# A change to a kernel

A Trainium2 kernel in raw Bass. Each change is traced through the code before it is run; then its result is given, and at the end why.

## The inputs

The reference program's inputs, by name, type and shape:

~~~text
L0_attn_a_x: float32 [8, 256, 256]
L0_attn_a_q_a_w: float32 [192, 256]
L0_attn_a_q_b_w: float32 [2048, 192]
L0_attn_a_kv_a_w: float32 [128, 256]
L0_attn_a_kv_b_w: float32 [3072, 64]
L0_attn_a_o_w: float32 [256, 2048]
L0_attn_b_wq: float32 [256, 16, 128]
L0_attn_b_wk: float32 [256, 16, 128]
L0_attn_b_wv: float32 [256, 16, 128]
L0_attn_b_wo: float32 [16, 128, 256]
L0_ffn_Wg: float32 [8, 256, 256]
L0_ffn_Wu: float32 [8, 256, 256]
L0_ffn_Wd: float32 [8, 256, 256]
L0_ffn_Wr: float32 [256, 8]
L0_ffn_temperature: float32 [1]
~~~

## The kernel

This version passes the check below. Parts that the changes do not touch are left out, as marked.

~~~python
from contextlib import ExitStack
import concourse.bass as bass
from concourse import mybir
import numpy as np
ALU = mybir.AluOpType
ACT = mybir.ActivationFunctionType
AX = mybir.AxisListType.X
F32 = mybir.dt.float32
F32R = mybir.dt.float32r
P = 128
B, T, D = 8, 256, 256
N = B * T
NT = N // P
KD = D // P
G = 512
NG = N // G
TG = G // P
BG = G // T
H = 16
HP = H // 2
QR, KVR, ROT, NOPE, VD = 192, 64, 64, 64, 128
E, F = 8, 256
EPS = 1e-5
GOLDEN_CENTER = 1.0 / np.e
GOLDEN_LOWER = 0.5 - np.log(4.0 / 3.0)
LOGIT_LOWER = float(np.log(GOLDEN_LOWER / (1.0 - GOLDEN_LOWER)))
A_PASS, A_K, A_ROT, A_V, A_O = 0, 256, 320, 576, 704
A_COLS = 1216
C_COSA, C_SINA, C_COSB, C_SINB, C_IDENT, C_MASK = 0, 256, 512, 768, 1024, 1152
C_COLS = 1408
S_QA, S_KVA, S_WR = 0, 256, 384
S_COLS = 392
class Core:
    pass
def norm_signals(nc, ctx, c, name):
    sem = lambda n: ctx.enter_context(nc.semaphore(f"{name}_{n}"))
    v = Core()
    v.moments, v.meanvar, v.shifted, v.rstd, v.normed = c.moments, c.meanvar, c.shifted, c.rstd, c.normed
    v.stats_done, v.var_done, v.rstd_done = sem("stats_done"), sem("var_done"), sem("rstd_done")
    v.normed_done, v.turned, v.hi_done, v.lo_done = sem("normed_done"), sem("turned"), sem("hi_done"), sem("lo_done")
    return v
def norm_stats(nc, c, v, dve, s):
    for i in range(TG):
        nc.vector.bn_stats(v.moments[:, i, :], c.x[:, s * TG + i, :]).then_inc(v.stats_done, 1)
    dve.wait_ge(v.stats_done, (2 * s + 1) * TG)
    for i in range(TG):
        nc.vector.bn_aggr(v.meanvar[:, s % 2, i, :], v.moments[:, i, :]).then_inc(v.stats_done, 1)
    dve.wait_ge(v.stats_done, (2 * s + 2) * TG)
    nc.vector.tensor_scalar(v.shifted[:, s % 2], v.meanvar[:, s % 2, :, 1], EPS, None, ALU.add).then_inc(v.var_done, 1)
def norm_rstd(nc, c, v, pool, s):
    pool.wait_ge(v.var_done, s + 1)
    nc.gpsimd.tensor_tensor(v.rstd[:, s % 2], v.shifted[:, s % 2], c.minus_half[:], ALU.pow).then_inc(v.rstd_done, 1)
def norm_rows(nc, c, v, dve, s):
    dve.wait_ge(v.rstd_done, s + 1)
    after(dve, v.turned, KD * s)
    for i in range(TG):
        ins = nc.vector.tensor_scalar(v.normed[:, i, :], c.x[:, s * TG + i, :], v.meanvar[:, s % 2, i, 0:1], v.rstd[:, s % 2, i:i + 1], ALU.subtract, ALU.mult)
    ins.then_inc(v.normed_done, 1)
def norm_turn(nc, c, v, pe, s, banks):
    pe.wait_ge(v.normed_done, s + 1)
    after(pe, v.lo_done, KD * s)
    for k in range(KD):
        for i in range(TG):
            ins = nc.tensor.transpose(banks[k][:, i * P:(i + 1) * P], v.normed[:, i, k * P:(k + 1) * P], c.ident)
        ins.then_inc(v.turned, 1)
def norm_hi(nc, c, v, act, s, banks):
    for k in range(KD):
        act.wait_ge(v.turned, KD * s + k + 1)
        nc.scalar.copy(c.xh[:, k, s * G:(s + 1) * G], banks[k]).then_inc(v.hi_done, 1)
def norm_lo(nc, c, v, dve, s, banks):
    for k in range(KD):
        dve.wait_ge(v.hi_done, KD * s + k + 1)
        g = slice(s * G, (s + 1) * G)
        nc.vector.tensor_tensor(c.xl[:, k, g], banks[k], c.xh[:, k, g].bitcast(F32), ALU.subtract).then_inc(v.lo_done, 1)
def matmul3(nc, out, left, right, start, stop):
    (lh, ll), (rh, rl) = left, right
    nc.tensor.matmul(out, ll, rh, start=start, stop=False)
    nc.tensor.matmul(out, lh, rl, start=False, stop=False)
    return nc.tensor.matmul(out, lh, rh, start=False, stop=stop)
def opening(nc, c, name, a, x, const, small, temperature, order, weights, stage, stage_in):
    with ExitStack() as ctx:
        sem = lambda n: ctx.enter_context(nc.semaphore(f"{name}_{n}"))
        sb = lambda n, s, d=F32: ctx.enter_context(nc.sbuf_tensor(f"{name}_{n}", s, d))
        small_in = sb("small_in", [P, KD, S_COLS])
        swapped = sb("swapped", [P, 2, G])
        x_in = [sem(f"x_in_{s}") for s in range(NG)]
        const_in, small_read, others_in, small_hi, small_lo = sem("const_in"), sem("small_read"), sem("others_in"), sem("small_hi"), sem("small_lo")
        half_set, wr_zero = sem("half_set"), sem("wr_zero")
        q1_ready, q2_ready, keys_ready = sem("q1_ready"), sem("q2_ready"), sem("keys_ready")
        q1_hi, q1_lo, q2_hi, q2_lo = sem("q1_hi"), sem("q1_lo"), sem("q2_hi"), sem("q2_lo")
        rope_read, swap_done, sin_done, rotated = sem("rope_read"), sem("swap_done"), sem("sin_done"), sem("rotated")
        keys_hi, keys_lo, turned, values_done = sem("keys_hi"), sem("keys_lo"), sem("turned"), sem("values_done")
        fold_ready, fold_hi = sem("fold_ready"), sem("fold_hi")
        norm, norm_banks = norm_signals(nc, ctx, c, "norm1"), [c.ps[:, 0, :], c.ps[:, 1, :]]
        Q1, Q2 = c.ps[:, 2, :], c.ps[:, 3, :]
        KEYS = lambda s: c.ps[:, 4 + s % 2, :]
        TURNED = lambda s: c.ps[:, 6 + s % 2, 0:TG * KVR]
        slot = lambda s: slice(s * G, (s + 1) * G)
        block = ctx.enter_context(nc.Block())
        @block.sync
        def _(sp):
            tiles = lambda s: slice(s * TG, (s + 1) * TG)
            rows = x.rearrange("(t p) d -> p t d", p=P)
            sp.dma_start(c.x[:, tiles(0), :], rows[:, tiles(0), :]).then_inc(x_in[0], 16)
            sp.dma_start(c.const[:], const).then_inc(const_in, 16)
            sp.dma_start(c.x[:, tiles(1), :], rows[:, tiles(1), :]).then_inc(x_in[1], 16)
            sp.dma_start(small_in[:], small).then_inc(small_read, 16)
            for s in range(2, NG):
                sp.dma_start(c.x[:, tiles(s), :], rows[:, tiles(s), :]).then_inc(x_in[s], 16)
            sp.dma_start(c.order[:], order.to_broadcast([P, E])).then_inc(others_in, 16)
            sp.dma_start(c.temperature[:], temperature.to_broadcast([P, 1])).then_inc(others_in, 16)
            sp.dma_start(stage[:], weights[0]).then_inc(stage_in, 16)
        @block.tensor
        def _(pe):
            def turn_rows(s):
                if s == 0:
                    pe.wait_ge(const_in, 16)
                norm_turn(nc, c, norm, pe, s, norm_banks)
            def project(s, parts):
                pe.wait_ge(norm.lo_done, KD * (s + 1))
                if s == 0:
                    pe.wait_ge(small_lo, 1)
                for m, out, read, count, ready in ((0, Q1, q1_lo, s, q1_ready), (1, Q2, q2_lo, s, q2_ready), (2, KEYS(s), swap_done, s - 1, keys_ready))[parts]:
                    after(pe, read, count)
                    col = slice(m * P, (m + 1) * P)
                    for k in range(KD):
                        ins = matmul3(nc, out, (c.sh[:, k, col], c.sl[:, k, col]), (c.xh[:, k, slot(s)], c.xl[:, k, slot(s)]), k == 0, k == KD - 1)
                    ins.then_inc(ready, 1)
            def turn_keys(s):
                pe.wait_ge(rope_read, s + 1)
                after(pe, values_done, s - 1)
                for i in range(TG):
                    t = s * TG + i
                    ins = nc.tensor.transpose(TURNED(s)[:, i * KVR:(i + 1) * KVR], a.keys[0:KVR, t * P:(t + 1) * P], c.ident[0:KVR, 0:KVR])
                ins.then_inc(turned, 1)
            turn_rows(0)
            project(0, slice(0, 2))
            turn_rows(1)
            project(0, slice(2, 3))
            for s in range(1, NG):
                if s + 1 < NG:
                    turn_rows(s + 1)
                project(s, slice(0, 3))
                turn_keys(s - 1)
            pe.wait_ge(stage_in, 16)
            pe.wait_ge(q2_lo, NG)
            for h, bank in ((0, Q1), (1, Q2)):
                fold_product(nc, bank, stage, h).then_inc(fold_ready, 1)
            turn_keys(NG - 1)
        @block.scalar
        def _(act):
            def split_small():
                act.wait_ge(small_read, 16)
                act.wait_ge(wr_zero, 1)
                nc.scalar.copy(c.sh[:], small_in[:, :, 0:S_WR])
                nc.scalar.copy(c.wr[:, :, 0:E], small_in[:, :, S_WR:S_WR + E]).then_inc(small_hi, 1)
            def queries(s):
                act.wait_ge(q1_ready, s + 1)
                nc.scalar.copy(a.q1h[:, slot(s)], Q1).then_inc(q1_hi, 1)
                act.wait_ge(q2_ready, s + 1)
                nc.scalar.copy(a.q2[:, slot(s)], Q2).then_inc(q2_hi, 1)
                act.wait_ge(rope_read, s + 1)
                after(act, rotated, s - 1)
                swap_a(nc, KEYS(s), swapped[:, s % 2, :]).then_inc(swap_done, 1)
            def keys_values(s):
                act.wait_ge(rotated, s + 1)
                nc.scalar.copy(in_fours(a.kh[:, slot(s)]), every_fourth(a.keys[:, slot(s)])).then_inc(keys_hi, 1)
                act.wait_ge(turned, s + 1)
                nc.scalar.copy(a.values[:, s * TG:(s + 1) * TG, :], TURNED(s).rearrange("p (t d) -> p t d", d=KVR)).then_inc(values_done, 1)
            norm_hi(nc, c, norm, act, 0, norm_banks)
            split_small()
            for s in range(NG):
                if s + 1 < NG:
                    norm_hi(nc, c, norm, act, s + 1, norm_banks)
                queries(s)
                if s >= 1:
                    keys_values(s - 1)
            for h, bank in ((0, Q1), (1, Q2)):
                act.wait_ge(fold_ready, h + 1)
                fold_upper(nc, bank, stage, a.wh[:, 0], h).then_inc(fold_hi, 1)
            keys_values(NG - 1)
        @block.vector
        def _(dve):
            def stats(s):
                dve.wait_ge(x_in[s], 16)
                norm_stats(nc, c, norm, dve, s)
            def split_small():
                dve.wait_ge(small_hi, 1)
                nc.vector.tensor_tensor(c.sl[:], small_in[:, :, 0:S_WR], c.sh[:].bitcast(F32), ALU.subtract)
                nc.vector.tensor_tensor(c.wr[:, :, E:2 * E], small_in[:, :, S_WR:S_WR + E], c.wr[:, :, 0:E].bitcast(F32), ALU.subtract).then_inc(small_lo, 1)
            def queries(s):
                dve.wait_ge(q1_hi, s + 1)
                nc.vector.tensor_tensor(a.q1l[:, slot(s)], Q1, a.q1h[:, slot(s)].bitcast(F32), ALU.subtract).then_inc(q1_lo, 1)
                dve.wait_ge(q2_hi, s + 1)
                nc.vector.tensor_tensor(a.q2[64:128, slot(s)], Q2[64:128], a.q2[64:128, slot(s)].bitcast(F32), ALU.subtract).then_inc(q2_lo, 1)
                dve.wait_ge(keys_ready, s + 1)
                times_table(nc.vector, c, a.keys[:, slot(s)], KEYS(s), ALL_ROWS, C_COSA).then_inc(rope_read, 1)
            nc.vector.memset(c.minus_half[:], -0.5).then_inc(half_set, 1)
            nc.vector.memset(c.wr[:].bitcast(F32), 0.0).then_inc(wr_zero, 1)
            stats(0)
            norm_rows(nc, c, norm, dve, 0)
            stats(1)
            norm_lo(nc, c, norm, dve, 0, norm_banks)
            split_small()
            norm_rows(nc, c, norm, dve, 1)
            for s in range(NG):
                if s + 2 < NG:
                    stats(s + 2)
                if s + 1 < NG:
                    norm_lo(nc, c, norm, dve, s + 1, norm_banks)
                if s + 2 < NG:
                    norm_rows(nc, c, norm, dve, s + 2)
                queries(s)
            dve.wait_ge(others_in, 32)
            nc.vector.reciprocal(c.inv_temperature[:], c.temperature[:])
            for h, bank in ((0, Q1), (1, Q2)):
                dve.wait_ge(fold_hi, h + 1)
                fold_lower(nc, bank, stage, a.wh[:, 0], a.wl[:, 0], h)
            dve.wait_ge(keys_hi, NG)
            keys_lo_parts(nc.vector, c, a, slot(NG - 1))
        @block.gpsimd
        def _(pool):
            def rotate(s):
                pool.wait_ge(swap_done, s + 1)
                after(pool, keys_lo, s - 1)
                rows = swapped[64:128, s % 2, :]
                times_table(nc.gpsimd, c, rows, rows, ROT_ROWS, C_SINA).then_inc(sin_done, 1)
                pool.wait_ge(sin_done, s + 1)
                pool.wait_ge(rope_read, s + 1)
                nc.gpsimd.tensor_tensor(a.keys[64:128, slot(s)], a.keys[64:128, slot(s)], swapped[64:128, s % 2, :], ALU.add).then_inc(rotated, 1)
            pool.wait_ge(half_set, 1)
            norm_rstd(nc, c, norm, pool, 0)
            norm_rstd(nc, c, norm, pool, 1)
            for s in range(NG):
                if s + 2 < NG:
                    norm_rstd(nc, c, norm, pool, s + 2)
                    pool.wait_ge(norm.rstd_done, s + 3)
                rotate(s)
                pool.wait_ge(rotated, s + 1)
                if s >= 1:
                    pool.wait_ge(keys_hi, s)
                    keys_lo_parts(nc.gpsimd, c, a, slot(s - 1)).then_inc(keys_lo, 1)
def every_fourth(keys):
    return keys.rearrange("p (t i b) -> p t b i", i=32, b=4)
def in_fours(keys):
    return keys.rearrange("p (t b i) -> p t b i", i=32, b=4)
def keys_lo_parts(engine, c, a, slot):
    return engine.tensor_tensor(in_fours(a.kl[:, slot]), every_fourth(a.keys[:, slot]), in_fours(a.kh[:, slot].bitcast(F32)), ALU.subtract)
def fold_product(nc, bank, stage, h):
    r = slice(64 * h, 64 * h + 64)
    for m in range(2):
        ins = nc.tensor.matmul(bank[:, m * KVR:(m + 1) * KVR], stage[r, A_PASS + m * P:A_PASS + (m + 1) * P], stage[r, A_K:A_K + KVR], start=True, stop=True)
    return ins
def fold_parts(bank, stage, w, h):
    rot = stage[:, A_ROT:A_ROT + 4 * ROT].rearrange("p (m h d) -> p m h d", m=2, h=2)
    return ((w[:, :, h, 0:KVR], bank[:, 0:2 * KVR].rearrange("p (m d) -> p m d", m=2)), (w[:, :, h, KVR:P], rot[:, :, h]))
# ... lines 257 to 261 left out
    for (upper, source), (lower, _) in zip(fold_parts(bank, stage, wh, h), fold_parts(bank, stage, wl, h)):
        ins = nc.vector.tensor_tensor(lower, source, upper.bitcast(F32), ALU.subtract)
    return ins
def fetch(sp, ahead):
    for buffer, source, signal in ahead:
        sp.dma_start(buffer, source).then_inc(signal, 16)
ALL_ROWS, ROT_ROWS = slice(0, P), slice(64, P)
def by_batch(ap):
    return ap.rearrange("p (b t) -> p b t", t=T)
def table(c, rows, col):
    return c.const[rows, col:col + T].unsqueeze(1).to_broadcast([rows.stop - rows.start, BG, T])
def swap_a(nc, src, swapped):
    nc.scalar.copy(swapped[64:96], src[96:128])
    return nc.scalar.copy(swapped[96:128], src[64:96])
# ... lines 276 to 278 left out
def times_table(engine, c, out, src, rows, col):
    return engine.tensor_tensor(by_batch(out), by_batch(src), table(c, rows, col), ALU.mult)
def after(engine, semaphore, count):
    if not isinstance(count, int) or count > 0:
        engine.wait_ge(semaphore, count)
PAIRS = 4
def moved(it, s, j, by):
    at = PAIRS * s + j + by
    return it + at // (PAIRS * NG), at // PAIRS % NG, at % PAIRS
def attention_a(nc, c, name, a, weights, stage, stage_in, norm, ahead):
    SQ, LEAD, SLOTS = 32, 6, HP * NG
    LANDED = 4 * 16
    with ExitStack() as ctx:
        sem = lambda n: ctx.enter_context(nc.semaphore(f"{name}_{n}"))
        sb = lambda n, s, d=F32: ctx.enter_context(nc.sbuf_tensor(f"{name}_{n}", s, d))
# ... lines 294 to 312 left out
        S = lambda j: c.ps[:, j % 2, :]
        INVERSE = c.ps[:, 2, :]
        PROJ = lambda h: c.ps[:, 3 + h, :]
        MIX = c.ps[:, 5, :]
        OUT = lambda i: c.ps[:, 7 - i, :]
        FOLD = lambda it: OUT(1) if it == 1 else INVERSE
# ... lines 319 to 324 left out
        def fold_after(n):
            it, s = at(n)
            return it + 2 if s == NG - 1 and it + 2 < HP else None
        first_bank = lambda n, h: c.ps[:, (3 + h, 5 - 3 * h)[n], :] if n < 2 else PROJ(h)
        raw_of = lambda n, h: a.keys[:, h * G:(h + 1) * G] if n == 1 else raw[:, h, :]
        swapped_of = lambda n, h: a.keys[:, (2 + h) * G:(3 + h) * G] if n == 1 else swapped[:, h, :]
# ... lines 331 to 333 left out
        def _(sp):
            def load(it):
                sp.wait_ge(wo_ready, it)
                after(sp, fold_rest, it - 1)
                sp.dma_start(stage[:], weights[it]).then_inc(stage_in, 16)
            def move_squares(n):
                sp.wait_ge(squares_done, PAIRS * (n + 1))
                after(sp, pv_done, n - 1)
                for q in range(4):
                    sp.dma_start(probsT[n % 2][:, q].rearrange("p g j i -> p (g j i)"), squares[n % 2][q * SQ:(q + 1) * SQ].rearrange("p b g j i -> p b (g j i)")).then_inc(landed[n % 2], 16)
            load(1)
            for n in range(SLOTS):
                move_squares(n)
                it, s = at(n)
                if s == 2 and it + 2 < HP:
                    load(it + 2)
            sp.wait_ge(landed[0], LANDED * (SLOTS // 2))
            fetch(sp, ahead)
        @block.tensor
        def _(pe):
            def fold_query(it, n):
                pe.wait_ge(stage_in, 16 * (it + 1))
                after(pe, spread_done, n)
                fold_product(nc, FOLD(it)[:, 0:P], stage, 0).then_inc(fold_ready, 1)
                pe.wait_ge(fold_ready, 2 * it - 1)
                fold_product(nc, FOLD(it)[:, P:2 * P], stage, 1).then_inc(fold_ready, 1)
            def fold_output(it, bank):
                for h in range(2):
                    ins = nc.tensor.matmul(bank[64 * h:64 * h + 64, 0:D], stage[:, A_V + h * KVR:A_V + (h + 1) * KVR], stage[:, A_O + h * D:A_O + (h + 1) * D], start=True, stop=True)
                ins.then_inc(wo_ready, 1)
            def project(n, h):
                (it, s), half = at(n), n // NG % 2
                if s == 0:
                    after(pe, fold_lo, it)
                    after(pe, fold_rest, it)
                free = 0 if n < 2 else h + 1 if n == 2 else 2 * n + h - 1
                after(pe, rope_read, free)
                after(pe, swap_done, free)
                g = slice(s * G, (s + 1) * G)
                out = first_bank(n, h)
                nc.tensor.matmul(out, wl[:, half, 0, h, :], a.q1h[:, g], start=True, stop=False)
                nc.tensor.matmul(out, wh[:, half, 0, h, :], a.q1l[:, g], start=False, stop=False)
                nc.tensor.matmul(out, wl[:, half, 1, h, :], a.q2[:, g], start=False, stop=False)
                nc.tensor.matmul(out, wh[:, half, 1, h, :], a.q2[:, g], start=False, stop=False)
                nc.tensor.matmul(out, wh[:, half, 0, h, :], a.q1h[:, g], start=False, stop=True).then_inc(proj_ready, 1)
            def scores(it, s, j):
                g = pair_no(it, s, j)
                b, h = batch_head(j)
                if b == 0:
                    pe.wait_ge(q_lo, 2 * slot_no(it, s) + h + 1)
                after(pe, exp_done, g - 1)
                keys = slice(s * G + b * T, s * G + (b + 1) * T)
                for q in range(2):
                    rows = slice(b * T + q * P, b * T + (q + 1) * P)
                    ins = matmul3(nc, S(j)[:, q * T:(q + 1) * T], (qh[:, s % 2, h, rows], ql[:, s % 2, h, rows]), (a.kh[:, keys], a.kl[:, keys]), True, True)
                ins.then_inc(scores_ready, 1)
            def turn_inverse(n):
                it, s = at(n)
                pe.wait_ge(wide_done, n + 1)
                after(pe, spread_done, n)
                if fold_after(n):
                    pe.wait_ge(fold_lo, fold_after(n))
                if s == 1 and it + 1 < HP:
                    pe.wait_ge(wo_lo, it + 2)
                for t in range(TG):
                    ins = nc.tensor.transpose(INVERSE[:, t * P:(t + 1) * P], wide[:, t].rearrange("p h d -> p (h d)"), c.ident)
                ins.then_inc(inverse_ready, 1)
            def mix(n, b):
                it, s = at(n)
                if b == 0:
                    pe.wait_ge(landed[n % 2], LANDED * (n // 2 + 1))
                    after(pe, mixed_done, n)
                for k in range(2):
                    for h in range(2):
                        columns = probsT[n % 2][:, :, k::2, 2 * b + h, :].rearrange("p a q i -> p q a i")
                        ins = nc.tensor.matmul(MIX[64 * h:64 * h + 64, b * T:(b + 1) * T], a.values[:, s * TG + b * 2 + k, :], columns, start=(k == 0), stop=(k == 1))
                if b == 1:
                    ins.then_inc(pv_done, 1)
            def output(n, i, bank=None):
                (it, s), half = at(n), n // NG % 2
                if i == 0:
                    pe.wait_ge(mix_lo, n + 1)
                    if s == 0:
                        pe.wait_ge(wo_lo, it + 1)
                if bank is None:
                    bank = OUT(i)
                    after(pe, out_added, 2 * n + i - 1)
                else:
                    pe.wait_ge(exp_done, PAIRS * SLOTS)
                for t in range(2):
                    tok = slice((2 * i + t) * P, (2 * i + t + 1) * P)
                    ins = matmul3(nc, bank[:, t * D:(t + 1) * D], (mh[:, s % 2, tok], ml[:, s % 2, tok]), (woh[:, half, :], wol[:, half, :]), True, True)
                ins.then_inc(out_ready, 1)
            def step(n, j):
                it, s = at(n)
                if exists(n, j, LEAD):
                    scores(*pair_at(n, j, LEAD))
                if j < 2 and n + 3 < SLOTS:
                    project(n + 3, j)
                if j == 0 and n >= 2:
                    output(n - 2, 1)
                if j == 3 and n >= 1:
                    output(n - 1, 0)
                if j == 0 and fold_after(n):
                    fold_query(fold_after(n), n)
                if j == 0 and s == 1 and it + 1 < HP:
                    pe.wait_ge(spread_done, n)
                    fold_output(it + 1, INVERSE)
                if j == 2:
                    mix(n, 0)
                    mix(n, 1)
                    turn_inverse(n)
                if n == SLOTS - 1 and j == 0:
                    pe.wait_ge(rope_read, 2 * SLOTS)
                    pe.wait_ge(swap_done, 2 * SLOTS)
                    norm_turn(nc, c, norm, pe, 0, norm_banks)
            pe.wait_ge(stage_in, 16)
            fold_output(0, OUT(0))
            for n in range(2):
                for h in range(2):
                    project(n, h)
            for j in range(2):
                scores(0, 0, j)
            for h in range(2):
                project(2, h)
            for j in range(2, PAIRS):
                scores(0, 0, j)
            fold_query(1, 0)
            for j in range(LEAD - PAIRS):
                scores(0, 1, j)
            for n in range(SLOTS):
                for j in range(PAIRS):
                    step(n, j)
            output(SLOTS - 2, 1)
            norm_turn(nc, c, norm, pe, 1, norm_banks)
            output(SLOTS - 1, 0, S(0))
            output(SLOTS - 1, 1, S(1))
            norm_turn(nc, c, norm, pe, 2, norm_banks)
        @block.scalar
        def _(act):
            def fold_query(it):
                act.wait_ge(fold_ready, 2 * it)
                for h in range(2):
                    ins = fold_upper(nc, FOLD(it)[:, h * P:(h + 1) * P], stage, wh[:, it % 2], h)
                ins.then_inc(fold_hi, 1)
            def fold_output(it, bank):
                act.wait_ge(wo_ready, it + 1)
                nc.scalar.copy(woh[:, it % 2, :], bank[:, 0:D]).then_inc(wo_hi, 1)
            def swap(n, h):
                act.wait_ge(rope_read, 2 * n + h + 1)
                after(act, rotated, 0 if n == 1 else 2 * n + h - 1)
                swap_a(nc, first_bank(n, h), swapped_of(n, h)).then_inc(swap_done, 1)
            def queries_hi(n, h):
                act.wait_ge(rotated, 2 * n + h + 1)
                after(act, scores_ready, PAIRS * (n - 2) + h + 3)
                nc.scalar.copy(qh[:, n % 2, h, :], raw_of(n, h)).then_inc(q_hi, 1)
            def exps(it, s, j):
                n, (b, h) = slot_no(it, s), batch_head(j)
                act.wait_ge(maxed, pair_no(it, s, j) + 1)
                after(act, squares_done, pair_no(it, s, j) - PAIRS + 1)
                after(act, inv_done, n - 1)
                for q in range(2):
                    ins = nc.scalar.activation(probs[:, j, q, :], S(j)[:, q * T:(q + 1) * T], ACT.Exp, bias=negmax[:, j, q:q + 1], accum_out=total[:, s % 2, 2 * b + q, h:h + 1])
                ins.then_inc(exp_done, 1)
            def take_inverse(n):
                act.wait_ge(inverse_ready, n + 1)
                after(act, mixed_done, n)
                nc.scalar.copy(spread[:], INVERSE).then_inc(spread_done, 1)
            def mixed_hi(n):
                act.wait_ge(mixed_done, n + 1)
                after(act, out_ready, 2 * (n - 1))
                nc.scalar.copy(mh[:, n % 2, :], mixed[:]).then_inc(mix_hi, 1)
            def step(n, j):
                it, s = at(n)
                if j == 3:
                    take_inverse(n)
                if exists(n, j, LEAD):
                    exps(*pair_at(n, j, LEAD))
                if j == 0 and n >= 1:
                    mixed_hi(n - 1)
                if j < 2 and n + 3 < SLOTS:
                    swap(n + 3, j)
                if j == 1 and fold_after(n):
                    fold_query(fold_after(n))
                if j == 1 and s == 1 and it + 1 < HP:
                    fold_output(it + 1, INVERSE)
                if j >= 2 and n + 3 < SLOTS:
                    queries_hi(n + 3, j - 2)
                if n == SLOTS - 1 and j == 0:
                    norm_hi(nc, c, norm, act, 0, norm_banks)
            fold_output(0, OUT(0))
            swap(0, 0)
            swap(0, 1)
            swap(1, 0)
            queries_hi(0, 0)
            swap(1, 1)
            queries_hi(0, 1)
            queries_hi(1, 0)
            exps(0, 0, 0)
            queries_hi(1, 1)
            exps(0, 0, 1)
            swap(2, 0)
            swap(2, 1)
            exps(0, 0, 2)
            queries_hi(2, 0)
            exps(0, 0, 3)
            queries_hi(2, 1)
            fold_query(1)
            exps(0, 1, 0)
            exps(0, 1, 1)
            for n in range(SLOTS):
                for j in range(PAIRS):
# ... lines 546 to 550 left out
        def _(dve):
            def fold_query(it):
                dve.wait_ge(fold_hi, it)
                for h in range(2):
                    (upper, source), _ = fold_parts(FOLD(it)[:, h * P:(h + 1) * P], stage, wh[:, it % 2], h)
                    ins = nc.vector.tensor_tensor(wl[:, it % 2, :, h, 0:KVR], source, upper.bitcast(F32), ALU.subtract)
                ins.then_inc(fold_lo, 1)
# ... lines 558 to 572 left out
            def row_max(it, s, j):
                dve.wait_ge(scores_ready, pair_no(it, s, j) + 1)
                nc.vector.tensor_reduce(negmax[:, j, :], S(j).rearrange("p (q t) -> p q t", q=2), AX, ALU.max, negate=True).then_inc(maxed, 1)
            def turn_squares(it, s, j):
                n = slot_no(it, s)
# ... lines 578 to 596 left out
            def step(n, j):
                it, s = at(n)
                last = it == HP - 1
                if exists(n, j, LEAD):
                    row_max(*pair_at(n, j, LEAD))
                if j == 2 and fold_after(n):
                    fold_query(fold_after(n))
                if j == 2 and s == 1 and not last:
                    fold_output(it + 1, INVERSE)
                if exists(n, j, LEAD - 1):
                    turn_squares(*pair_at(n, j, LEAD - 1))
                if j == 0 and n >= 1:
                    normalise(n - 1)
                if j < 2 and n + 3 < SLOTS:
                    rope(n + 3, j)
                if j == 2 and n + 3 < SLOTS:
                    sines(n + 3, 1)
                if j in (1, 2) and n >= 2:
                    add_out(n - 2, j - 1)
                if j == 3 and n + 1 < SLOTS:
                    invert(n + 1)
                if last and s >= 2 and j == 2:
                    normalise_stats(s - 2)
                if last and s >= 2 and j == 3:
                    norm_rows(nc, c, norm, dve, s - 2)
                if last and s == 3 and j == 1:
                    norm_lo(nc, c, norm, dve, 0, norm_banks)
# ... lines 624 to 727 left out
PARTS_B = [slice(0, 2), slice(2, 3)]
def flat_b(w):
    return w.rearrange("p a k d -> p (a k d)")
def first_banks_b(c):
    return [c.ps[:, bank, :] for bank in (0, 1, 3, 2)]
def first_weights_b(nc, b):
    def upper(act):
# ... lines 735 to 749 left out
    for i, bank in enumerate(first_banks_b(c)):
# ... lines 751 to 754 left out
def attention_b(nc, c, name, b, w_qkv, w_out, stage, wo_stage, stage_in, wo_in, own_norm, norm, ahead):
    W, SQ, LEAD = T + P, 32, 7
    LANDED = 4 * 16
    with ExitStack() as ctx:
        sem = lambda n: ctx.enter_context(nc.semaphore(f"{name}_{n}"))
        sb = lambda n, s, d=F32: ctx.enter_context(nc.sbuf_tensor(f"{name}_{n}", s, d))
# ... lines 761 to 776 left out
        S = lambda j: c.ps[:, j % 2, :]
        PROJ = lambda i: c.ps[:, 3 + i % 2, :]
        VALUES = c.ps[:, 2, :]
        FIRST = first_banks_b(c)
        MIX = lambda h: c.ps[:, 5 + h, :]
        OUT = c.ps[:, 7, :]
        span = [slice(0, P), slice(P, W)]
        flat, parts = flat_b, PARTS_B
        LAST = (HP - 1, NG - 1, PAIRS - 1)
        ROPES = 4 * NG * HP
# ... lines 787 to 796 left out
        def _(sp):
            def move_squares(n):
                sp.wait_ge(squares_done, PAIRS * (n + 1))
                after(sp, pv_done, PAIRS * (n - 1))
                for a in range(4):
                    sp.dma_start(probsT[:, n % 2, a].rearrange("p k j i -> p (k j i)"), squares[a * SQ:(a + 1) * SQ, n % 2].rearrange("p b k j i -> p b (k j i)")).then_inc(landed[n % 2], 16)
            fetch(sp, ahead)
            for it in range(HP):
                for s in range(NG):
                    move_squares(slot_no(it, s))
                    if s == 0 and it + 1 < HP:
                        sp.wait_ge(w_lo, 2 * (it + 1))
                        sp.dma_start(stage[:], w_qkv[it + 1]).then_inc(stage_in, 16)
                    if s == 1 and it + 1 < HP:
                        sp.wait_ge(wo_lo, it + 1)
                        sp.dma_start(wo_stage[:], w_out[it + 1]).then_inc(wo_in, 16)
        @block.tensor
        def _(pe):
            def project(it, half, s, i):
                n = slot_no(it, s)
                if i == 0 and s == 0:
                    pe.wait_ge(w_lo, 2 * it + 1)
                pe.wait_ge(rope_read, 4 * n + i - 1)
                pe.wait_ge(swap_done, 4 * n + i - 1)
                col = slice((i // 2) * P, (i // 2) * P + P)
                g = slice(s * G, (s + 1) * G)
                for k in range(KD):
                    ins = matmul3(nc, PROJ(i), (wh[:, half, i % 2, k, col], wl[:, half, i % 2, k, col]), (c.xh[:, k, g], c.xl[:, k, g]), k == 0, k == KD - 1)
                ins.then_inc(proj_ready, 1)
            def project_values(it, half, s, i):
# ... lines 827 to 830 left out
                for t in range(2):
                    tok = slice(s * G + (2 * i + t) * P, s * G + (2 * i + t + 1) * P)
                    for k in range(KD):
                        ins = matmul3(nc, VALUES[:, t * 2 * P:(t + 1) * 2 * P], (c.xh[:, k, tok], c.xl[:, k, tok]), (wh[:, half, 2, k, :], wl[:, half, 2, k, :]), k == 0, k == KD - 1)
                ins.then_inc(vproj_ready, 1)
            def scores(it, s, j):
                g = pair_no(it, s, j)
                h, b = j // 2, j % 2
                if b == 0:
                    pe.wait_ge(rotated, 4 * slot_no(it, s) + 2 * h + 2)
                after(pe, maxed, g - 1)
                for q in range(2):
                    ins = nc.tensor.matmul(S(j)[:, span[q]], qk[:, s % 2, 2 * h, b * T + q * P:b * T + (q + 1) * P], qk[:, s % 2, 2 * h + 1, b * T:b * T + (q + 1) * P], start=True, stop=True)
                ins.then_inc(scores_ready, 1)
            def mix(it, s, j):
                n = slot_no(it, s)
                h, b = j // 2, j % 2
                if j == 0:
                    pe.wait_ge(landed[s % 2], LANDED * (2 * it + s // 2 + 1))
                    pe.wait_ge(values_done, 2 * n + 2)
                if b == 0:
                    after(pe, mix_lo, 2 * n + h - 1)
                out = MIX(h)[:, b * T:(b + 1) * T]
                v = lambda k: values[:, s % 2, 2 * b + k, h * P:(h + 1) * P]
                columns = lambda kinds: probsT[:, s % 2, :, kinds, j, :].rearrange("p a k i -> p k a i")
                nc.tensor.matmul(out, v(0), columns(slice(0, 2)), start=True, stop=False)
                nc.tensor.matmul(out[:, P:T], v(1), columns(slice(2, 3)), start=False, stop=True).then_inc(pv_done, 1)
            def output(it, half, s, t, bank=OUT, before=1):
                n = slot_no(it, s)
                if t == 0:
                    pe.wait_ge(mix_lo, 2 * n + 2)
                    if s == 0:
                        pe.wait_ge(wo_lo, it + 1)
                if bank is not OUT:
                    pe.wait_ge(exp_done, PAIRS * NG * HP)
                after(pe, out_added, TG * n + t + 1 - before)
                tok = slice(t * P, (t + 1) * P)
                for h in range(2):
                    ins = matmul3(nc, bank[:, h * D:(h + 1) * D], (mh[:, s % 2, h, tok], ml[:, s % 2, h, tok]), (woh[:, half, h, :], wol[:, half, h, :]), True, True)
                ins.then_inc(out_ready, 1)
            def step(it, half, s, j):
                first, last = is_first(it), is_last(it)
                if exists(it, s, j, LEAD):
                    scores(*moved(it, s, j, LEAD))
                if not (first and s == 0 and j == 0):
                    mix(*moved(it, s, j, -1))
                if j == 0 and not (last and s >= NG - 2):
                    for i in (2, 3):
                        project(*later(it, half, s, 2), i)
                if j == 1 and not (last and s == NG - 1):
                    project_values(*later(it, half, s, 1), 0)
                if j == 0 and not (first and s <= 1):
                    output(*later(it, half, s, -2), 3)
                if j >= 2 and not (first and s == 0):
                    output(*later(it, half, s, -1), j - 2)
                if j == 2 and not (last and s >= 1):
                    for i in (0, 1):
                        project(*later(it, half, s, 3), i)
                if j == 3 and not (last and s == NG - 1):
                    project_values(*later(it, half, s, 1), 1)
                if j == 3 and not (first and s == 0):
                    output(*later(it, half, s, -1), 2)
                if last and s == 3 and j == 0:
                    pe.wait_ge(swap_done, ROPES)
                    norm_turn(nc, c, norm, pe, 0, norm_banks)
            def head_pair(it, half):
                for s in range(NG):
                    for j in range(PAIRS):
                        step(it, half, s, j)
            norm_turn(nc, c, own_norm, pe, 2, own_banks)
            project(0, 0, 1, 0)
            project(0, 0, 1, 1)
            scores(0, 0, 0)
            scores(0, 0, 1)
            project(0, 0, 1, 2)
            project(0, 0, 1, 3)
            scores(0, 0, 2)
            scores(0, 0, 3)
            pe.wait_ge(swap_done, 4)
            project_values(0, 0, 0, 0)
            norm_turn(nc, c, own_norm, pe, 3, own_banks)
            pe.wait_ge(own_norm.lo_done, KD * (NG - 1))
            project(0, 0, 2, 0)
            project(0, 0, 2, 1)
            scores(0, 1, 0)
            scores(0, 1, 1)
            project_values(0, 0, 0, 1)
            scores(0, 1, 2)
            pe.wait_ge(own_norm.lo_done, KD * NG)
            for it in range(HP):
                head_pair(it, it % 2)
            mix(*LAST)
            output(HP - 1, 1, NG - 2, 3, S(0), 3)
            norm_turn(nc, c, norm, pe, 1, norm_banks)
            output(HP - 1, 1, NG - 1, 0, S(1), 3)
            output(HP - 1, 1, NG - 1, 1, OUT, 3)
            output(HP - 1, 1, NG - 1, 2, S(0), 3)
            output(HP - 1, 1, NG - 1, 3, S(1), 3)
            norm_turn(nc, c, norm, pe, 2, norm_banks)
        @block.scalar
        def _(act):
            def split_hi(it, half, part):
                act.wait_ge(stage_in, 16 * (it + 1))
                if part == 0:
                    after(act, proj_ready, 4 * NG * (it - 1))
                else:
                    after(act, vproj_ready, 2 * NG * (it - 1))
                nc.scalar.copy(flat(wh[:, half, parts[part]]), flat(stage[:, parts[part]])).then_inc(w_hi, 1)
            def split_wo(it, half):
                act.wait_ge(wo_in, 16 * (it + 1))
                after(act, out_ready, TG * NG * (it - 1))
                nc.scalar.copy(woh[:, half], wo_stage[:]).then_inc(wo_hi, 1)
            def swap(it, s, i):
                m = 4 * slot_no(it, s) + i
                act.wait_ge(rope_read, m + 1)
                after(act, rotated, m - 1)
                swap_b(nc, PROJ(i), swapped[:, i % 2, :]).then_inc(swap_done, 1)
            def exps(it, s, j):
                g = pair_no(it, s, j)
                act.wait_ge(maxed, g + 1)
                for q in range(2):
                    ins = nc.scalar.activation(probs[:, j, span[q]], probs[:, j, span[q]], ACT.Exp, scale=-1.0, bias=negmax[:, j, q:q + 1], accum_out=total[:, j, q:q + 1])
                ins.then_inc(exp_done, 1)
            def take_values(it, s, i):
                n = slot_no(it, s)
                act.wait_ge(vproj_ready, 2 * n + i + 1)
                after(act, pv_done, PAIRS * (n - 1))
                nc.scalar.copy(values[:, s % 2, 2 * i:2 * i + 2, :], VALUES.rearrange("p (t d) -> p t d", t=2)).then_inc(values_done, 1)
            def mixed_hi(it, s, h):
                n = slot_no(it, s)
                act.wait_ge(pv_done, PAIRS * n + 2 * h + 2)
                after(act, out_ready, TG * (n - 1))
                nc.scalar.copy(mh[:, s % 2, h, :], MIX(h)).then_inc(mix_hi, 1)
            def step(it, half, s, j):
                first, last = is_first(it), is_last(it)
                if exists(it, s, j, LEAD):
                    exps(*moved(it, s, j, LEAD))
                if s == 0 and j == 2 and not last:
                    split_hi(it + 1, 1 - half, 0)
                if s == 1 and j == 2 and not last:
                    split_hi(it + 1, 1 - half, 1)
                if s == 2 and j == 2 and not last:
                    split_wo(it + 1, 1 - half)
                if j == 0 and not (first and s == 0):
                    mixed_hi(*moved(it, s, 0, -PAIRS)[:2], 1)
                if j == 0 and not (last and s >= NG - 2):
                    swap(*moved(it, s, 0, 2 * PAIRS)[:2], 2)
                    swap(*moved(it, s, 0, 2 * PAIRS)[:2], 3)
                if j == 2:
                    mixed_hi(it, s, 0)
                if j in (1, 3) and not (last and s == NG - 1):
                    take_values(*moved(it, s, 0, PAIRS)[:2], j // 2)
                if j == 2 and not (last and s >= 1):
                    swap(*moved(it, s, 0, 3 * PAIRS)[:2], 0)
                    swap(*moved(it, s, 0, 3 * PAIRS)[:2], 1)
                if last and s == 3 and j == 0:
                    norm_hi(nc, c, norm, act, 0, norm_banks)
            def head_pair(it, half):
                for s in range(NG):
                    for j in range(PAIRS):
                        step(it, half, s, j)
            norm_hi(nc, c, own_norm, act, 2, own_banks)
            swap(0, 1, 0)
            swap(0, 1, 1)
            exps(0, 0, 0)
            exps(0, 0, 1)
            swap(0, 1, 2)
            swap(0, 1, 3)
            exps(0, 0, 2)
            exps(0, 0, 3)
            take_values(0, 0, 0)
            norm_hi(nc, c, own_norm, act, 3, own_banks)
            swap(0, 2, 0)
# ... lines 1004 to 1094 left out
            def head_pair(it):
                for s in range(NG):
                    for j in range(PAIRS):
                        step(it, s, j)
# ... lines 1099 to 1145 left out
        def _(pool):
            norm_rstd(nc, c, own_norm, pool, 2)
            norm_rstd(nc, c, own_norm, pool, 3)
            pool.wait_ge(own_norm.rstd_done, NG)
            for i in range(4):
                pool.wait_ge(swap_done, i + 1)
                nc.gpsimd.tensor_tensor(qk[:, 0, i, :], qk[:, 0, i, :], swapped[:, i % 2, :], ALU.subtract).then_inc(rotated, 1)
            def rotate(n):
                for i in range(4):
                    m = 4 * n + i
                    pool.wait_ge(swap_done, m + 1)
                    rows, other = qk[:, n % 2, i, :], swapped[:, i % 2, :]
                    times_table(nc.gpsimd, c, other, other, ALL_ROWS, C_SINB).then_inc(sin_done, 1)
                    pool.wait_ge(sin_done, m - 3)
                    pool.wait_ge(rope_read, m + 1)
                    nc.gpsimd.tensor_tensor(rows, rows, other, ALU.add).then_inc(rotated, 1)
            for n in range(1, NG * HP):
                rotate(n)
            for s in range(NG):
                norm_rstd(nc, c, norm, pool, s)
def experts(nc, c, name, weights, stage, stage_in, own_norm, ahead=(), norm=None, result=None, b=None):
    with ExitStack() as ctx:
        sem = lambda n: ctx.enter_context(nc.semaphore(f"{name}_{n}"))
        sb = lambda n, s, d=F32: ctx.enter_context(nc.sbuf_tensor(f"{name}_{n}", s, d))
# ... lines 1170 to 1184 left out
        GATE = lambda m: c.ps[:, 2 * m, :]
        UP = lambda m: c.ps[:, 2 * m + 1, :]
        OUT = lambda i: c.ps[:, 4 + i, :].rearrange("p (t d) -> p t d", d=D)
        norm_banks, own_banks = [c.ps[:, 6, :], c.ps[:, 7, :]], [GATE(1), UP(1)]
        PRODUCTS = lambda s: c.ps[:, 4 + s, :]
        LOGITS = c.ps[:, 4, 0:NT * 2 * E].rearrange("p (t w) -> p t w", w=2 * E)
        TURNS = E // 2
# ... lines 1192 to 1194 left out
        def _(sp):
            fetch(sp, ahead)
            with sp.Fori(1, TURNS) as it:
                for e in range(2):
                    sp.wait_ge(w_lo, 2 * it - 1 + e)
                    sp.dma_start(stage[:, e], weights[bass.ds(2 * it + e, 1)].squeeze(0)).then_inc(stage_in[e], 16)
            if result:
                out, stored = result
                for s in range(NG):
                    sp.wait_ge(out_added, 2 * (8 * (TURNS - 1) + 4 + s) + 2)
                    t = slice(s * TG, (s + 1) * TG)
                    sp.dma_start(out[:, t, :], c.x[:, t, :]).then_inc(stored[s], 16)
                for s in range(NG):
                    sp.wait_ge(stored[s], 16)
        @block.gpsimd
        def _(pool):
            def side(ins, count):
                ins.then_inc(sided, 1)
                pool.wait_ge(sided, count)
            pool.wait_ge(chained, 3)
            side(nc.gpsimd.tensor_scalar(lo_side[:], z[:], LOGIT_LOWER, None, ALU.is_ge), 1)
            side(nc.gpsimd.tensor_scalar(hi_side[:], z[:], 0.0, None, ALU.is_le), 2)
            side(nc.gpsimd.tensor_tensor(lo_side[:], lo_side[:], hi_side[:], ALU.mult), 3)
            pool.wait_ge(distances_exp, 2)
            side(nc.gpsimd.tensor_tensor(near[:], near[:], lo_side[:], ALU.mult), 4)
            if norm:
                for s in range(2):
                    norm_rstd(nc, c, norm, pool, s)
        @block.tensor
        def _(pe):
            def router_products():
                for s in range(NG):
# ... lines 1227 to 1231 left out
                    for k in range(KD):
                        nc.tensor.matmul(PRODUCTS(s), c.wr[:, k, :], c.xl[:, k, g], start=(k == 0), stop=False)
                        ins = nc.tensor.matmul(PRODUCTS(s), c.wr[:, k, :], c.xh[:, k, g], start=False, stop=(k == KD - 1))
                    ins.then_inc(products_ready, 1)
            def router_turn():
                pe.wait_ge(flat_done, NG)
                for t in range(NT):
                    ins = nc.tensor.transpose(LOGITS[:, t, :], flat_logits[:, t * P:(t + 1) * P], c.ident[0:2 * E, 0:2 * E])
                ins.then_inc(logits_ready, 1)
            def gate_up(it, e, s, first=False):
# ... lines 1242 to 1279 left out
            router_turn()
            gate_up(0, 0, 0, True)
            turn(0, True, False)
            with pe.Fori(1, TURNS - 1) as it:
                turn(it, False, False)
            turn(TURNS - 1, False, True)
        @block.scalar
        def _(act):
            def router_flat():
                for s in range(NG):
                    act.wait_ge(products_ready, s + 1)
                    nc.scalar.copy(flat_logits[:, s * G:(s + 1) * G], PRODUCTS(s)[0:2 * E]).then_inc(flat_done, 1)
            def router_exps():
                act.wait_ge(chained, 3)
                nc.scalar.activation(inh[:], z[:], ACT.Exp, scale=-1.0).then_inc(distances_exp, 1)
                act.wait_ge(chained, 7)
                nc.scalar.activation(near[:], dist[:], ACT.Exp, scale=-1.0 / 0.1)
                nc.scalar.activation(far[:], dist[:], ACT.Exp, scale=-1.0 / 0.3).then_inc(distances_exp, 1)
            def split_hi(it, e):
                act.wait_ge(stage_in[e], 16 * (it + 1))
                if not (isinstance(it, int) and it == 0):
                    act.wait_ge(out_ready, 2 * (8 * it + 4 * e - 4))
                nc.scalar.copy(flat(wh, e), flat(stage, e)).then_inc(w_hi, 1)
            def activate(it, e, s, m):
                n = 8 * it + 4 * e + s
                act.wait_ge(gated, 4 * n + 2 * m + 1)
                if not (isinstance(it, int) and it == 0 and e == 0 and s == 0):
                    act.wait_ge(hid_done, 2 * n + m - 1)
                nc.scalar.activation(silu[:, m, :], GATE(m), ACT.Silu).then_inc(silu_done, 1)
            def hidden_hi(it, e, s, m):
                n = 8 * it + 4 * e + s
                act.wait_ge(hid_done, 2 * n + m + 1)
                if not (isinstance(it, int) and it == 0 and e == 0 and s < 2):
                    act.wait_ge(out_ready, 2 * (n - 1))
                nc.scalar.copy(hh[:, s % 2, m, :], hidden[:, m, :]).then_inc(hi_done, 1)
            def turn(it, last):
                for e in range(2):
                    for s in range(NG):
                        activate(it, e, s, 0)
                        activate(it, e, s, 1)
                        hidden_hi(it, e, s, 0)
                        hidden_hi(it, e, s, 1)
                        if s == 1 and not (last and e == 1):
                            split_hi(*((it, 1) if e == 0 else (it + 1, 0)))
                        if s == 1 and last and e == 1 and b:
                            first_weights_b(nc, b)[0](act)
                        if last and e == 1 and s == 2 and norm:
                            norm_hi(nc, c, norm, act, 0, norm_banks)
            split_hi(0, 0)
            norm_hi(nc, c, own_norm, act, NG - 1, own_banks)
            router_flat()
            router_exps()
            turn(0, False)
            with act.Fori(1, TURNS - 1) as it:
                turn(it, False)
            turn(TURNS - 1, True)
            if norm:
                norm_hi(nc, c, norm, act, 1, norm_banks)
        @block.vector
        def _(dve):
            done = [0]
            def step(ins):
                done[0] += 1
                ins.then_inc(chained, 1)
                dve.wait_ge(chained, done[0])
# ... lines 1345 to 1446 left out
            router_distances()
            turn(0, True, False)
            with dve.Fori(1, TURNS - 1) as it:
                turn(it, False, False)
            turn(TURNS - 1, False, True)
            add_out(TURNS - 1, 1, NG - 1)
            if norm:
                norm_lo(nc, c, norm, dve, 1, norm_banks)
def hybrid_kernel(nc, x, const, order, small, temperature, wa, wb_qkv, wb_out, wf, out):
    with ExitStack() as ctx:
        sb = lambda n, s, d=F32: ctx.enter_context(nc.sbuf_tensor(n, s, d))
# ... lines 1458 to 1460 left out
        c.const = sb("const", [P, C_COLS])
        c.ident = c.const[:, C_IDENT:C_IDENT + P]
        c.order = sb("order", [P, E])
        c.temperature, c.inv_temperature = sb("temperature", [P, 1]), sb("inv_temperature", [P, 1])
        c.sh, c.sl = sb("sh", [P, KD, S_WR], F32R), sb("sl", [P, KD, S_WR], F32R)
        c.wr = sb("wr", [P, KD, P], F32R)
        c.minus_half = sb("minus_half", [P, TG])
        a_stage = sb("a_stage", [P, A_COLS])
# ... lines 1469 to 1473 left out
        a_in, b_in, bo_in = (ctx.enter_context(nc.semaphore(n)) for n in ("a_weights_in", "b_weights_in", "b_output_weights_in"))
        f1_in, f2_in = ([ctx.enter_context(nc.semaphore(f"{f}_weights_in_{e}")) for e in ("even", "odd")] for f in ("f1", "f2"))
        stored = [ctx.enter_context(nc.semaphore(f"stored_{s}")) for s in range(NG)]
# ... lines 1477 to 1480 left out
        c.ps = ctx.enter_context(nc.psum_tensor("ps", [P, 8, 512], F32))
        with ExitStack() as inner:
            sa = lambda n, s, d=F32: inner.enter_context(nc.sbuf_tensor(n, s, d))
# ... lines 1484 to 1491 left out
        with ExitStack() as inner:
            sb, sem = lambda n, s, d=F32: inner.enter_context(nc.sbuf_tensor(n, s, d)), lambda n: inner.enter_context(nc.semaphore(f"ab_{n}"))
# ... lines 1494 to 1523 left out
def kernel(**inputs):
# ... lines 1525 to 1558 left out
    args = [nc.dram_tensor(n, a.shape, _mybir.dt.from_np(a.dtype), kind="ExternalInput").ap() for n, a in arrays.items()]
    out = nc.dram_tensor("out_0", (N, D), _mybir.dt.float32, kind="ExternalOutput").ap()
# ... lines 1561 to 1564 left out
~~~

## The check

Each version is built for the chip and then run in the instruction-level simulator with its race detector on. The run must end, and the outputs must be finite and agree with the reference within bounds. A version can fail by a data race, a semaphore race, a deadlock, NaN or inf, wrong values, a read of memory that it has not written, or a refusal by the build. The simulator fills memory that was never written with NaN and refuses most reads of bytes that still belong to an earlier tile. The race detector takes semaphore waits and drains, with what follows from them, as order. Queue order serves between TensorE's matmuls and transposes, except in the row-tile case below; on another engine it does not order a compute instruction's write after an earlier compute instruction's read, whatever the distance. It also counts as data races, when nothing orders them, two engines on one PSUM bank and 32-partition quadrant, reads included; two matmuls from different row tiles of one tiling mode into one bank and quadrant; and two Pool instructions in which different Q7 cores both read or both write the same 16 partitions, the cores being counted from each operand's start partition. A wait on an engine's compute instruction covers its earlier compute instructions. Most reads of SBUF or PSUM bytes last written under another tensor's name are refused, padding included.

## Change 1, to the kernel above

~~~diff
--- before.py
+++ after.py
@@ -72,6 +72,9 @@
         dve.wait_ge(v.hi_done, KD * s + k + 1)
         g = slice(s * G, (s + 1) * G)
         nc.vector.tensor_tensor(c.xl[:, k, g], banks[k], c.xh[:, k, g].bitcast(F32), ALU.subtract).then_inc(v.lo_done, 1)
+def keep_running(nc, c, bank, count):
+    for _ in range(count):
+        nc.tensor.matmul(bank[:, 0:P], c.ident, c.ident, start=True, stop=True)
 def matmul3(nc, out, left, right, start, stop):
     (lh, ll), (rh, rl) = left, right
     nc.tensor.matmul(out, ll, rh, start=start, stop=False)
@@ -133,12 +136,18 @@
                     t = s * TG + i
                     ins = nc.tensor.transpose(TURNED(s)[:, i * KVR:(i + 1) * KVR], a.keys[0:KVR, t * P:(t + 1) * P], c.ident[0:KVR, 0:KVR])
                 ins.then_inc(turned, 1)
+            pe.wait_ge(wr_zero, 1)
+            for _ in range(40):
+                nc.tensor.matmul(c.ps[:, 7, 0:KD * P], c.wr[:, 0, :], c.wr[:].rearrange("p k e -> p (k e)"), start=True, stop=True)
             turn_rows(0)
+            keep_running(nc, c, c.ps[:, 7, :], 8)
             project(0, slice(0, 2))
             turn_rows(1)
             project(0, slice(2, 3))
             for s in range(1, NG):
                 if s + 1 < NG:
+                    if s == 2:
+                        keep_running(nc, c, c.ps[:, 7, :], 8)
                     turn_rows(s + 1)
                 project(s, slice(0, 3))
                 turn_keys(s - 1)
@@ -147,6 +156,7 @@
             for h, bank in ((0, Q1), (1, Q2)):
                 fold_product(nc, bank, stage, h).then_inc(fold_ready, 1)
             turn_keys(NG - 1)
+            keep_running(nc, c, c.ps[:, 0, :], 10)
         @block.scalar
         def _(act):
             def split_small():
@@ -452,6 +462,7 @@
             for n in range(2):
                 for h in range(2):
                     project(n, h)
+            keep_running(nc, c, S(0), 14)
             for j in range(2):
                 scores(0, 0, j)
             for h in range(2):
@@ -466,9 +477,11 @@
                     step(n, j)
             output(SLOTS - 2, 1)
             norm_turn(nc, c, norm, pe, 1, norm_banks)
+            keep_running(nc, c, S(0), 6)
             output(SLOTS - 1, 0, S(0))
             output(SLOTS - 1, 1, S(1))
             norm_turn(nc, c, norm, pe, 2, norm_banks)
+            keep_running(nc, c, INVERSE, 6)
         @block.scalar
         def _(act):
             def fold_query(it):
@@ -920,13 +933,16 @@
             for it in range(HP):
                 head_pair(it, it % 2)
             mix(*LAST)
+            keep_running(nc, c, VALUES, 6)
             output(HP - 1, 1, NG - 2, 3, S(0), 3)
             norm_turn(nc, c, norm, pe, 1, norm_banks)
+            keep_running(nc, c, VALUES, 12)
             output(HP - 1, 1, NG - 1, 0, S(1), 3)
             output(HP - 1, 1, NG - 1, 1, OUT, 3)
             output(HP - 1, 1, NG - 1, 2, S(0), 3)
             output(HP - 1, 1, NG - 1, 3, S(1), 3)
             norm_turn(nc, c, norm, pe, 2, norm_banks)
+            keep_running(nc, c, VALUES, 6)
         @block.scalar
         def _(act):
             def split_hi(it, half, part):
~~~

### Trace

1. The hunks, in order.
 - `keep_running`: `count` matmuls, F32 `c.ident` by F32 `c.ident`, into columns 0:128 of a bank, start and stop both set, no semaphore.
 - `opening`, PE start: a wait `wr_zero >= 1`, then 40 F32R matmuls of `c.wr` into bank 7 columns 0:256. After `turn_rows(0)`: 8 fillers on bank 7. At s == 2: 8 more on bank 7. At the end: 10 on bank 0.
 - `attention_a`: 14 on `S(0)` (bank 0) before the first scores; 6 on `S(0)` after `norm_turn(...1...)`; 6 on `INVERSE` (bank 2) at the end.
 - `attention_b`: 6, 12 and 6 on `VALUES` (bank 2) in the tail.

2. Operand legality. `c.wr` is `[P, KD, P]` F32R, so the stationary is [128,128] and the moving operand flattens to [128,256]. The output is 256 fp32 = 1 KiB, inside one 2 KiB bank. `c.ident` is [128,128] F32, and the output is 128 columns. PE reads SBUF and writes PSUM, and both operands of each matmul share one dtype. `router_products` already uses `c.wr[:, k, :]` as F32R, zero padding included. The names `nc`, `c`, `S`, `INVERSE` and `VALUES` are all in scope. Legal.

3. Who writes `c.wr` before the 40 matmuls? `nc.vector.memset(c.wr[:].bitcast(F32), 0.0).then_inc(wr_zero, 1)` covers all of it and is the second DVE instruction, with no wait in front. `pe.wait_ge(wr_zero, 1)` orders the read after it and cannot hang. The products are zeros, hence finite.

4. Does ACT overwrite `c.wr` while PE still reads it? `split_small` on ACT waits only for `small_read` and `wr_zero`, neither of which covers the PE reads. However, ACT's first call is `norm_hi(..., 0, ...)`, which waits `turned >= 1` and then 2. Those increments sit on the last transposes of `turn_rows(0)`, later on PE than the 40 matmuls. The Trainium skill (TensorE) states that MATMULs start and complete in program order, so the reads are over. DVE's write of columns E:2E waits `small_hi`, later still. No write-after-read race.

5. `c.ident` in the fillers: the first `keep_running` follows `turn_rows(0)`, which does `pe.wait_ge(const_in, 16)`. All later fillers follow that on PE. The const load is the one printed writer of that buffer. Initialised and ordered.

6. Bank 7 in `opening`. Its user there is `TURNED(s)` for odd s. In the loop, s=1 ends with `turn_keys(0)` (bank 6); s=2 runs the 8 fillers, then `turn_rows(3)`, `project(2)` and `turn_keys(1)`, the first key data in bank 7. ACT reads `TURNED(1)` after `turned >= 2`, which comes after the fillers. Trip s=3 adds nothing before `turn_keys(2)`. KEYS are banks 4 and 5, Q1/Q2 banks 2 and 3, norm banks 0 and 1. Nothing live is hit, and no other engine touches bank 7 meanwhile.

7. Bank 0 at the end of `opening`. Could `norm_hi` or `norm_lo` of group 3 still read it? `project(3, ...)` waited `pe.wait_ge(norm.lo_done, KD * (s + 1))` = 8, all eight increments. DVE's `norm_lo` itself waits `hi_done`, so ACT's reads are covered too. Row tiles: `fold_product` uses row tiles 0 and 64, but on banks 2 and 3; the fillers use K=128.

8. `attention_a`, 14 fillers on bank 0. `first_bank` gives banks 3, 4 for n=0 and 5, 2 for n=1, and `fold_output(0, OUT(0))` is bank 7. No scores exist yet, so neither `row_max` nor `exps` has read bank 0 in this block. The bank's earlier readers were closed in step 7. `scores(0,0,0)` then starts its own groups with start=True, after the fillers in PE order.

9. The 6 fillers on `S(0)` after `norm_turn(1)` come before `output(SLOTS - 1, 0, S(0))`, whose `pe.wait_ge(exp_done, PAIRS * SLOTS)` used to guard the bank. Is the old reader of pair 126 finished? The last scores, g=127, waited only `exp_done >= 126`, that is pairs 0..125. Pair 126 is in bank 0, so this wait is insufficient.

10. Another chain exists. `norm_turn` for s=1 has `after(pe, v.lo_done, KD * s)` = 2. `lo_done` 2 comes from DVE `norm_lo(0)` at n=31, j=1, which waits `hi_done` 2 from ACT `norm_hi(0)` at n=31, j=0. ACT's last `exps`, pair 127, runs at position 127-6=121, which is n=30, j=1: earlier on ACT. DVE's last `row_max` is at the same position, earlier than `norm_lo(0)`. A wait on an engine's compute instruction covers its earlier compute instructions, so both reads of bank 0 precede the fillers. The order holds even without `exp_done` 128.

11. `INVERSE` at the end of `attention_a`. Its last reader is `take_inverse(31)` on ACT at n=31, j=3. `norm_turn` for s=2 waits `lo_done >= 4`, hence DVE `norm_lo(1)`, hence `hi_done >= 4` from ACT `norm_hi(1)`. The printed ACT step issues only `norm_hi` 0, so group 1 must follow the loop in the omitted lines, after `take_inverse(31)`. `output(31, 0)` also waited `mix_lo >= 32`. The DVE fold readers are from earlier slots. Ordered.

12. Might `norm_banks` of `attention_a` (omitted) include bank 2, so that the fillers destroy turned rows? `norm_turn(0)` at n=31, j=0 waits for `rope_read` and `swap_done`, the readers of PROJ banks 3 and 4. `turn_inverse(31)` then writes bank 2 at j=2 with waits only on `wide_done` and `spread_done`; sharing would already collide with `norm_hi(0)` in the passing kernel. Likewise bank 0 cannot be one, since `output` overwrites `S(0)` right after group 1. Banks 3 and 4 are what fits.

13. `VALUES` in `attention_b`. Its last content is `project_values` for slot 31, read by `take_values` on ACT. `mix` of slot 31, j=0, does `pe.wait_ge(values_done, 2 * n + 2)` = 64, the final increment, well before `mix(*LAST)`. Bank 2 is therefore free for all 24 fillers. For the omitted `norm_banks`: `norm_turn(0)` runs at s=3, j=0, one step before that wait, and guards itself with `swap_done` alone, so it targets the PROJ banks and not bank 2.

14. `has_written` and later users. Each filler clears bits over its whole bank, so an open group there would be damaged. In bank 7, bank 0 and bank 2 at these points no group is open: `matmul3` groups close before the next call and none straddles a filler. The experts use bank 2 as `GATE(1)`, written by PE again before any read.

15. Weighing: no fault was found. No increments were added, and the one new wait is met by an unconditional memset. The riskiest access is the filler on `S(0)` ahead of the `exp_done` wait, closed by `after(pe, v.lo_done, KD * s)` in `norm_turn`; next is `c.wr`, closed by `act.wait_ge(v.turned, ...)` in `norm_hi`. The forecast is a pass, with the omitted norm banks as the remaining doubt.

Verdict before the run: it passes the check (chance of passing: 94 in 100).

### Result

The version passed the check. It also gave the right result on a Trainium2 chip.

## Why change 1 passed

A near version failed with a data race:

~~~text
PsumBankConflict: PSUM bank conflict (core 0): Activation READ(ps) and the earlier PE WRITE(ps) both use PSUM bank 2, partitions 0-31, and nothing orders them: the earlier instruction is PE instruction #114 and engine Activation is only synchronized with PE instructions through #96.
Prior Instruction I-191 :  PE Matmult out=[dt.float32@ps_set+1024:[[4096, 128], [1, 128]]] in=[dt.float32@const_set+1024:[[1408, 128], [1, 128]], dt.float32@const_set+1024:[[1408, 128], [1, 128]]] start_tensor_calc=True stop_tensor_calc=True tile_size=(128, 128) tile_position=(0, 0) 
[cut]
~~~

From that version to this one:

~~~diff
--- before.py
+++ after.py
@@ -148,5 +148,5 @@
                 if s + 1 < NG:
                     if s == 2:
-                        keep_running(nc, c, Q1, 8)
+                        keep_running(nc, c, c.ps[:, 7, :], 8)
                     turn_rows(s + 1)
                 project(s, slice(0, 3))
~~~

The filler most easily misplaced is the one under `if s == 2:` in `opening`. It runs before `turn_rows(3)` with no wait of its own, so its bank must have no reader at that moment. `keep_running(nc, c, c.ps[:, 7, :], 8)` keeps it right. Bank 7 there belongs only to `TURNED(s)` for odd s, first filled by `turn_keys(1)` after the fillers, and ACT reads it only after `turned >= 2`.

The near version passed `Q1`, which is bank 2. The message shows it: an identity matmul (`const_set` twice) into `ps_set+1024`, 1024 / 512 = bank 2, against an ACT read.

Counting PE matmuls and transposes: 40 warm-ups, 8 transposes, 8 fillers, 12, 8, 6, 8, and 6 for Q1 of s = 1 give 96. The message says ACT is synchronized through #96, the `q1_ready` increment. Six for Q2, six for keys and four transposes reach 112, so #114 is a filler. The reader is likely `nc.scalar.copy(a.q1h[:, slot(s)], Q1)` with s = 1. The wait `after(pe, read, count)` on `q1_lo` comes only later, in `project(2, ...)`.

The deciding rule, in the message and the Trainium skill on PSUM: two engines on one bank and quadrant must be ordered.

The trace in hindsight. The forecast was right. Step 6 decided it: it walked bank 7 through trips 1 to 3 and set Q1/Q2 apart in banks 2 and 3; bank 2 is the one the near version hit. Step 10 closed `S(0)` by `lo_done` and the earlier `exps` and `row_max`, both at n = 30, j = 1 (127 - 6 = 121). Steps 11, 12 and 13 rested partly on left-out lines: ACT's `norm_hi` for group 1 and the members of `norm_banks`. The check's pass settles that those fillers meet no unordered reader in the simulator; the chip result was right as well.

To carry over. When filler matmuls without semaphores are added to a PE stream, list for each call the last reader of its PSUM bank on ACT and DVE, and find the PE wait before the call that covers it; a wait in the next real writer comes too late.
